# A change to a kernel

A Trainium2 kernel in raw Bass. Each change is traced through the code before it is run; then its result is given, and at the end why.

## The inputs

From the reference program:

~~~python
kernel_name = 'mk_conv_attn_hybrid_d4_conv_nchw1024_r4_e5d30c'
~~~

The reference program's inputs, by name, type and shape:

~~~text
x: float32 [8, 256, 16, 16]
L0_conv_theta_w: float32 [128, 256]
L0_conv_theta_b: float32 [128]
L0_conv_phi_w: float32 [128, 256]
L0_conv_phi_b: float32 [128]
L0_conv_g_w: float32 [128, 256]
L0_conv_g_b: float32 [128]
L0_conv_wz_w: float32 [256, 128]
L0_conv_wz_b: float32 [256]
L0_conv_bn_gamma: float32 [256]
L0_conv_bn_beta: float32 [256]
L1_conv_w1: float32 [64, 256, 1, 1]
L1_conv_peg_w: float32 [64, 1, 3, 3]
L1_conv_peg_b: float32 [64]
L1_conv_w2: float32 [64, 64, 3, 3]
L1_conv_w3: float32 [256, 64, 1, 1]
L1_conv_bn1_g: float32 [64]
L1_conv_bn1_b: float32 [64]
L1_conv_bn1_m: float32 [64]
L1_conv_bn1_v: float32 [64]
L1_conv_bn2_g: float32 [64]
L1_conv_bn2_b: float32 [64]
L1_conv_bn2_m: float32 [64]
L1_conv_bn2_v: float32 [64]
L1_conv_bn3_g: float32 [256]
L1_conv_bn3_b: float32 [256]
L1_conv_bn3_m: float32 [256]
L1_conv_bn3_v: float32 [256]
L2_attn_w_in: float32 [256, 768]
L2_attn_b_in: float32 [768]
L2_attn_w_out: float32 [256, 256]
L2_attn_b_out: float32 [256]
L2_ffn_weight: float32 [256, 256]
L3_attn_w_q: float32 [256, 256]
L3_attn_w_k: float32 [256, 256]
L3_attn_w_v: float32 [256, 256]
L3_attn_w_o: float32 [256, 256]
L3_ffn_We: float32 [8, 256, 256]
L3_ffn_be: float32 [8, 256]
L3_ffn_Wr: float32 [8, 256]
L3_ffn_br: float32 [8]
L3_ffn_Wo: float32 [256, 256]
L3_ffn_bo: float32 [256]
~~~

## The kernel

This version passes the check below. Parts that the changes do not touch are left out, as marked.

~~~python
from contextlib import ExitStack
import concourse.bass as bass
from concourse import mybir
F32 = mybir.dt.float32
BF16 = mybir.dt.bfloat16
I32 = mybir.dt.int32
ALU = mybir.AluOpType
ACT = mybir.ActivationFunctionType
AX = mybir.AxisListType
P = 128
BATCH, CH, IMG = 8, 256, 16
PIX = IMG * IMG
TOK = BATCH * PIX
NC2 = CH // P
INTER = 128
POOLED = PIX // 4
QUART = TOK // 4
WID = 64
PAD = IMG + 2
HEADS, DH = 16, 16
GROUPS = 4
EXPERTS = 8
SLOT = 32
QMAX = 2.0 ** 15 - 1.0
MIN_ABS = 1e-12
ROUND_1 = 1.5 * 2.0 ** 23
ROUND_256 = 1.5 * 2.0 ** 31
SQRT2 = 1.4142135
EPS = 1e-5
MASKED = -1e30
QUARTERS = (2, 0, 3, 1)
def columns(*fields):
    at, out = 0, {}
    for name, width in fields:
        out[name] = (at, width)
        at += width
    return out, at
FIX, FIX_N = columns(("ident", P), ("ones", P), ("stack", P), ("tie", 2 * EXPERTS),
                     ("low_half", 1), ("half_sign", 1), ("half_shift", 1), ("minus_half", 2))
FIXB, FIXB_N = columns(("ident", P), ("tri0", 4 * P), ("tri1", 2 * P))
# ... lines 41 to 45 left out
QUANT = W1["peg_b"][0]
WT, WT_N = columns(("in0", NC2 * 3 * CH), ("out0", NC2 * CH), ("in1", NC2 * 3 * CH), ("out1", NC2 * CH),
                   ("tern", NC2 * CH), ("bv0", CH), ("bo0", CH), ("bq0", NC2), ("bk0", NC2))
WM, WM_N = columns(("We", NC2 * EXPERTS * CH), ("Wr", NC2 * EXPERTS), ("Wo", NC2 * CH), ("be", CH), ("bo", NC2),
                   ("br", 2 * EXPERTS))
UNITS = 3 * GROUPS
RING = 6
OUT_LEAD = 0
BODY = 12
PT_RING = 9
STACKS = 3
LAG = 6
PARTS_OF_MAX = 2
Q_PARTS = (0, 0, 1, 1, 0, 2)
K_PARTS = (0, 1, 0, 1, 2, 0)
STACK = DH * len(Q_PARTS)
MAX_ROWS = PARTS_OF_MAX * HEADS // GROUPS
MAX_AT, BIAS_AT = STACK, STACK + MAX_ROWS
BIAS_ROWS = 6
def attention():
    out = [("S", u, u) for u in range(UNITS)]
    out += [("MS", g, 3 * g + 2) for g in range(GROUPS)]
    out += [("M", g, 3 * g + 4) for g in range(GROUPS)]
    out += [("X", u, u + LAG) for u in range(UNITS)]
    for g in range(GROUPS):
        last = 3 * (g | 1) + LAG
        out += [("O0", g, last + 4), ("O1", g, last + 4), ("OX", g, last + 6)]
    return out
LONG = ("V", "PR", "FF", "E")
FLOW = {
# ... lines 76 to 87 left out
AHEAD = {1: 6, 2: 12}
NORM_AHEAD = {1: {"LNa": 9, "LNb": 10}, 2: {"LNa": 15, "LNb": 16}}
BODIES = [(0, b) for b in range(BATCH)] + [(2, b) for b in range(BATCH)]
def body(stage, batch):
    return BODIES.index((stage - stage % 2, batch))
# ... lines 93 to 107 left out
JOBS = ("S", "M", "X", "OX", "T", "Q", "K", "V", "AT", "PR", "FF", "R", "GT", "GB", "E", "CT")
SETTLED = {"LNa": 2, "MS": 1, "OX": 1, "R": 1, "RT": 3, "E": 1}
def settled(piece):
    return SETTLED.get(piece[0], 0) + (piece[0] == "RT" and piece[3] == 3)
# ... lines 112 to 128 left out
    def __init__(self):
        self.bank, self.after, self.total = {}, {}, {}
        jobs = 0
        for p in in_order("tensor"):
            if p[0] in JOBS:
                self.bank[p] = jobs % RING
                jobs += 1
            self.add(p, [(name, k) for name, k in signals(p, self.bank.get(p)) if name.startswith("bank")])
        for p in in_order("others"):
            self.add(p, [(name, k) for name, k in signals(p, self.bank.get(p)) if not name.startswith("bank")])
    def add(self, piece, signalled):
        for name, k in signalled:
            self.total[name] = self.total.get(name, 0) + k
            self.after[piece, name] = self.total[name]
COUNTS = Counts()
def build(nc, x_in, fix_in, fixb_in, bias_in, w0_in, w1_in, wt_in, wm_in, parts_dram, out):
    ctx = ExitStack()
    with ctx:
        def sb(name, shape, dt=F32, c=ctx):
            return c.enter_context(nc.sbuf_tensor(name, shape, dt))
        def sem(name):
            return ctx.enter_context(nc.semaphore(name))
        ps = ctx.enter_context(nc.psum_tensor("ps", [P, 8, 512], F32))
# ... lines 152 to 155 left out
        X = sb("X", [P, 2 * BATCH, CH])
        def F(name, lo=0, n=None):
            at, w = FIX[name]
            return fix[:, at + lo:at + lo + (w - lo if n is None else n)]
        def FB(name, lo=0, n=None):
            at, w = FIXB[name]
            return fixb[:, at + lo:at + lo + (w - lo if n is None else n)]
        def T(name, lo=0, n=None):
            at, w = WT[name]
            return wt[:, at + lo:at + lo + (w - lo if n is None else n)]
        def M(name, lo=0, n=None):
            at, w = WM[name]
            return wm[:, at + lo:at + lo + (w - lo if n is None else n)]
# ... lines 169 to 179 left out
        folded = sem("folded")
        with ExitStack() as c1:
            def eb(name, shape, dt=F32):
                return sb(name, shape, dt, c1)
# ... lines 184 to 221 left out
            x2 = z
            turned_we = (xp[:, 0, :], xp[:, 1, :], ph[:, :])
            turned_be = pool_w[:, 0, 0:NC2 * EXPERTS]
            TURN_BANK = (2, 3, 4, 6, 7, 0, 6, 3)
            FOLD_BANK = (5, 2, 0, 1, 2, 4, 5, 6)
            BE_TURN_BANK, BE_FOLD_BANK = 4, 5
            def expert(e):
                return M("We").rearrange("p (c n) -> p c n", c=NC2)[:, :, e * CH:(e + 1) * CH]
            def A0(name, lo_=0, n=None):
                a_, w_ = W0[name]
                return w0[:, a_ + lo_:a_ + lo_ + (w_ - lo_ if n is None else n)]
            def A1(name, lo_=0, n=None):
                a_, w_ = W1[name]
                return w1[:, a_ + lo_:a_ + lo_ + (w_ - lo_ if n is None else n)]
            cols = iter(range(112))
            def col(n=1):
                c = [next(cols) for _ in range(n)]
                return small[:, c[0]:c[0] + n]
# ... lines 240 to 256 left out
            fold_turned = sem("fold_turned")
            fold_turned_out = sem("fold_turned_out")
            fold_done = sem("fold_done")
# ... lines 260 to 273 left out
            y_done = sem("y_done")
            y_out = sem("y_out")
            z_done = sem("z_done")
            z_out = sem("z_out")
            z_var = sem("z_var")
            z_pow = sem("z_pow")
            z_affine = sem("z_affine")
            z_scaled = sem("z_scaled")
# ... lines 282 to 290 left out
            scale_ready = sem("scale_ready")
# ... lines 292 to 316 left out
            def _(pool):
# ... lines 318 to 324 left out
                def z_deviation(o):
                    pool.wait_ge(z_var, o + 1)
                    pool.tensor_tensor(z_rstd[:, o:o + 1], z_ve[:, o:o + 1], F("minus_half", 0, 1), ALU.pow)\
                        .then_inc(z_pow, 1)
                def add_x(o, n):
                    q = QUARTERS[n]
                    pool.wait_ge(z_scaled, 4 * o + n + 1)
                    x_ = x1[:, o, q * QUART:(q + 1) * QUART]
                    pool.tensor_tensor(x_, x_, xc[:, o, q * QUART:(q + 1) * QUART], ALU.add).then_inc(x1_by_pool, 1)
                z_deviation(0)
                add_x(0, 0)
# ... lines 336 to 340 left out
            def _(pe):
                def turn_expert(e):
                    for hh in range(NC2):
                        for c in range(NC2):
                            mm = pe.transpose(ps[:, TURN_BANK[e], hh * CH + c * P:hh * CH + (c + 1) * P],
                                              expert(e)[:, c, hh * P:(hh + 1) * P], F("ident"))
                    mm.then_inc(fold_turned, 1)
                def fold_expert(e):
                    pe.wait_ge(fold_turned_out, e + 1)
                    for c in range(NC2):
                        for hh in range(NC2):
                            mm = pe.matmul(ps[:, FOLD_BANK[e], c * CH:(c + 1) * CH],
                                           turned_we[e % 3][:, hh * CH + c * P:hh * CH + (c + 1) * P],
                                           M("Wo", hh * CH, CH), start=(hh == 0), stop=(hh == 1))
                    mm.then_inc(fold_done, 1)
                pe.wait_ge(w0_loaded, 16)
                for q in range(4):
# ... lines 358 to 387 left out
                for p in range(4):
# ... lines 389 to 391 left out
                    if p % 2:
                        mm.then_inc(turned, 1)
                pe.wait_ge(fold_turned_out, 3)
                pe.wait_ge(folded, 2)
                for hb in range(2):
                    pe.wait_ge(turned_out_act if hb else turned_out_dve, 1)
# ... lines 398 to 408 left out
                for o in range(NC2):
                    for q in range(4):
                        if o == 0 and q == 2:
                            pe.wait_ge(folded, 3)
                        if o == 0 and q == 3:
                            pe.wait_ge(tern_scaled, 1)
                        pe.matmul(ps[:, (6 + 4 * o + q) % 8, :], A0("wz", o * P, P), ys[:, q * QUART:(q + 1) * QUART],
                                  start=True, stop=True).then_inc(z_done, 1)
                def all_max(k, ready):
                    pe.wait_ge(max_ready, ready)
                    pe.matmul(ps[:, 7, 0:P], gmax[k].broadcast_to([P, P]), F("ident"), start=True, stop=True)\
                      .then_inc(max_rows, 1)
                for e in range(3, 6):
                    pe.wait_ge(z_out, e - 2)
                    turn_expert(e)
                pe.wait_ge(z_out, 4)
                fold_expert(3)
                pe.wait_ge(z_out, 5)
                fold_expert(4)
                pe.wait_ge(z_out, 8)
                turn_expert(6)
                turn_expert(7)
                fold_expert(5)
                fold_expert(6)
                all_max(0, 1)
                fold_expert(7)
                pe.wait_ge(folded, 6)
                for c in range(NC2):
                    mm = pe.transpose(ps[:, BE_TURN_BANK, c * EXPERTS:(c + 1) * EXPERTS],
                                      M("be", c * P, P)[0:EXPERTS, :], F("ident")[0:EXPERTS, 0:EXPERTS])
                mm.then_inc(fold_turned, 1)
                pe.wait_ge(wq_ready, 1)
                for q in range(4):
                    pe.wait_ge(parts_ready, q + 1)
                    if q == 0:
                        pe.wait_ge(folded, 7)
                        pe.wait_ge(fold_turned_out, 8)
                    k = 0
                    for part in (hi, lo):
                        for c in range(NC2):
                            o = c * TOK + q * QUART
                            mm = pe.matmul(ps[:, q, :], w1q[:, c, :], part[:, o:o + QUART], start=(k == 0), stop=(k == 3))
                            k += 1
                    mm.then_inc(conv_done, 1)
                pe.wait_ge(fold_turned_out, 9)
                for c in range(NC2):
                    mm = pe.matmul(ps[0:EXPERTS, BE_FOLD_BANK, 0:CH], turned_be[:, c * EXPERTS:(c + 1) * EXPERTS],
                                   M("Wo", c * CH, CH), start=(c == 0), stop=(c == 1))
                mm.then_inc(fold_done, 1)
                all_max(1, 2)
                pe.wait_ge(folded, 9)
                for k, (src, wgt) in enumerate(((hp1, dwq), (hp2, w2q))):
                    for q in range(4):
                        pe.wait_ge(parts_ready, 4 + 4 * k + q + 1)
                        for tap in range(9):
                            dy, dx = divmod(tap, 3)
                            mm = pe.matmul(ps[:, 4 * (1 - k) + q, :], wgt[:, tap, :],
                                           src[:, 2 * q:2 * q + 2, dy:dy + IMG, dx:dx + IMG],
                                           start=(tap == 0), stop=(tap == 8))
                        mm.then_inc(conv_done, 1)
                    all_max(2 + k, 3 + k)
                for q in range(4):
                    pe.wait_ge(parts_ready, 12 + q + 1)
                    for o in range(NC2):
                        n = 2 * q + o
                        pe.matmul(ps[:, (4 + n) % 8, :], w3q[:, o * P:(o + 1) * P], hq3[:, q * QUART:(q + 1) * QUART],
                                  start=True, stop=True).then_inc(conv_done, 1)
                for n in range(8):
                    pe.wait_ge(x2_ready, 2 * (n // 2) + 2)
# ... lines 478 to 484 left out
            def _(act):
                def expert_turned(e):
                    act.wait_ge(fold_turned, e + 1)
                    act.activation(turned_we[e % 3], ps[:, TURN_BANK[e], :], ACT.Copy).then_inc(fold_turned_out, 1)
                def expert_folded(e):
                    act.wait_ge(fold_done, e + 1)
                    act.activation(expert(e), ps[:, FOLD_BANK[e], :].rearrange("p (c n) -> p c n", c=NC2),
                                   ACT.Copy).then_inc(folded, 1)
                act.wait_ge(w0_loaded, 16)
                for q in range(4):
                    act.wait_ge(theta_done, q + 1)
                    act.activation(th[:, q * QUART:(q + 1) * QUART], ps[:, q, :], ACT.Identity,
                                   bias=A0("theta_b")).then_inc(theta_out, 1)
                act.wait_ge(phi_done, 1)
                act.activation(ph[:, :], ps[:, 4, :], ACT.Identity, bias=A0("phi_b")).then_inc(phi_out, 1)
                act.wait_ge(w1_loaded, 16)
                act.activation(qsign[:], w1[:, 0:QUANT], ACT.Sign).then_inc(signs, 1)
# ... lines 502 to 504 left out
                act.activation(sc[:].rearrange("p n b m -> p (n b m)"), sc[:].rearrange("p n b m -> p (n b m)"), ACT.Exp,
                               scale=float(INTER) ** -0.5).then_inc(exped, 1)
                expert_turned(2)
                expert_folded(0)
                expert_folded(1)
                act.wait_ge(turned, 2)
                act.activation(at[:, 2:4, :].rearrange("p a n -> p (a n)"), ps[:, 1, :], ACT.Copy).then_inc(turned_out_act, 1)
                yb = ys[:, :].rearrange("p (h k r n) -> p h r k n", h=2, k=2, r=2)
                for hb in range(2):
                    act.wait_ge(y_done, hb + 1)
                    for par in range(2):
                        act.activation(yb[:, hb, par], ps[:, 2 + 2 * par + hb, :].rearrange("p (k n) -> p k n", k=2),
                                       ACT.Copy).then_inc(y_out, 1)
                def z_to_sbuf(o, q):
                    act.wait_ge(z_done, 4 * o + q + 1)
                    act.activation(z[:, o, q * QUART:(q + 1) * QUART], ps[:, (6 + 4 * o + q) % 8, :], ACT.Identity,
                                   bias=A0("wz_b", o, 1)).then_inc(z_out, 1)
                def scale_z(o, n):
                    sl = slice(QUARTERS[n] * QUART, (QUARTERS[n] + 1) * QUART)
                    act.wait_ge(z_affine, o + 1)
                    act.activation(x1[:, o, sl], z[:, o, sl], ACT.Identity, scale=z_a[:, o:o + 1],
                                   bias=z_b[:, o:o + 1]).then_inc(z_scaled, 1)
                expert_folded(2)
                for q in range(4):
                    z_to_sbuf(0, q)
                z_to_sbuf(1, 0)
                z_to_sbuf(1, 1)
                scale_z(0, 0)
                z_to_sbuf(1, 2)
                z_to_sbuf(1, 3)
                scale_z(0, 1)
                scale_z(0, 2)
                scale_z(0, 3)
                expert_turned(3)
                expert_turned(4)
                for n in range(4):
                    scale_z(1, n)
                expert_turned(5)
                expert_folded(3)
                expert_folded(4)
                expert_turned(6)
                expert_turned(7)
                expert_folded(5)
                expert_folded(6)
                act.wait_ge(scale_ready, 1)
                for q in range(4):
                    sl = slice(q * QUART, (q + 1) * QUART)
                    act.activation(r256[:, :, sl], x1[:, :, sl], ACT.Copy, bias=ROUND_256, scale=isc[0]).then_inc(rounded, 1)
                    act.activation(r1[:, :, sl], x1[:, :, sl], ACT.Copy, bias=ROUND_1, scale=isc[0]).then_inc(rounded, 1)
                expert_folded(7)
                act.wait_ge(fold_turned, 9)
                act.activation(turned_be, ps[:, BE_TURN_BANK, 0:NC2 * EXPERTS], ACT.Copy).then_inc(fold_turned_out, 1)
                act.wait_ge(fold_done, 9)
                act.activation(M("be")[0:EXPERTS, :], ps[0:EXPERTS, BE_FOLD_BANK, 0:CH], ACT.Copy).then_inc(folded, 1)
                for k in range(1, 4):
                    act.wait_ge(scale_ready, k + 1)
                    for q in range(4):
                        sl = slice(q * QUART, (q + 1) * QUART)
                        src = ps[:, q, :] if k == 1 else h[:, sl]
                        act.activation(n256[:, sl], src, ACT.Copy, bias=ROUND_256, scale=fac[k]).then_inc(rounded, 1)
                        act.activation(n1[:, sl], src, ACT.Copy, bias=ROUND_1, scale=facn[k]).then_inc(rounded, 1)
                    if k < 3:
                        for q in range(4):
                            sl = slice(q * QUART, (q + 1) * QUART)
                            act.wait_ge(conv_done, 4 * k + q + 1)
                            act.activation(h[:, sl], ps[:, 4 * (2 - k) + q, :], ACT.Relu, bias=bnb[k - 1],
                                           scale=aff_a[k - 1]).then_inc(relu_out, 1)
                for q in range(4):
                    sl = slice(q * QUART, (q + 1) * QUART)
                    for o in range(NC2):
                        act.wait_ge(res_added, 2 * q + o + 1)
                        act.activation(x2[:, o, sl], pre[:, o, sl], ACT.Relu, bias=bnb[2][:, o:o + 1]).then_inc(x2_ready, 1)
                for n in range(0, 8, 2):
                    act.wait_ge(tok_done, n + 1)
                    act.activation(X[:, 2 * n:2 * n + 2, :].rearrange("p a n -> p (a n)"), ps[:, (4 + n) % 8, :],
                                   ACT.Copy).then_inc(tok_out_act, 1)
            @block.vector
            def _(dve):
                steps = [0]
                def settle(ins):
                    steps[0] += 1
                    ins.then_inc(dve_done, 1)
                    dve.wait_ge(dve_done, steps[0])
# ... lines 588 to 607 left out
                dve.tensor_tensor(gt[:], ps[:, 5, :].rearrange("p (a n) -> p a n", a=4),
                                  A0("g_b").unsqueeze(1).broadcast_to([P, 4, INTER]), ALU.add).then_inc(g_out, 1)
                dve.wait_ge(signs, 1)
                dve.wait_ge(fix_loaded, 16)
                def quantised(name, dst):
                    a_, n_ = W1[name]
                    m_, s_ = qbits[:, a_:a_ + n_], qsign[:, a_:a_ + n_]
                    return dve.tensor_tensor(dst, m_, s_, ALU.mult)
# ... lines 616 to 623 left out
                settle(dve.tensor_reduce(sc_max[:], s_ps, AX.X, ALU.max))
                dve.tensor_tensor(sc3, s_ps, sc_max[:].unsqueeze(2).broadcast_to(wide), ALU.subtract).then_inc(shifted, 1)
                dve.wait_ge(exped, 1)
                settle(dve.tensor_reduce(sc_sum[:], sc3, AX.X, ALU.add))
                settle(dve.reciprocal(sc_inv[:], sc_sum[:]))
                dve.tensor_tensor(sc3, sc3, sc_inv[:].unsqueeze(2).broadcast_to(wide), ALU.mult).then_inc(weights_ready, 1)
                for tap in range(9):
                    op = dve.tensor_scalar(dwq[:, tap, :], F("stack"), pegq[:, tap:tap + 1], None, ALU.mult)
# ... lines 632 to 634 left out
                for k, v_ in enumerate(("v1", "v2", "v3")):
                    dve.tensor_scalar(inv_ve[k], A1(v_), EPS, None, ALU.add).then_inc(bn_ve, 1)
                dve.wait_ge(bn_pow, 3)
                for k in range(3):
# ... lines 639 to 649 left out
                dve.tensor_reduce(tern_sum[:], T("tern"), AX.X, ALU.add, apply_absolute_value=True)\
# ... lines 651 to 653 left out
                   .then_inc(tern_scaled, 1)
                dve.wait_ge(tern_scaled, 1)
                settle(dve.reciprocal(tern_inv, tern_scale))
                settle(dve.tensor_scalar(T("tern"), T("tern"), tern_inv, ROUND_1, ALU.mult, ALU.add))
                settle(dve.tensor_scalar(T("tern"), T("tern"), ROUND_1, -1.0, ALU.subtract, ALU.max))
                settle(dve.tensor_scalar(T("tern"), T("tern"), 1.0, tern_scale, ALU.min, ALU.mult))
                def stats_of(o, quarters):
                    for q in quarters:
                        dve.wait_ge(z_out, 4 * o + q + 1)
                        op = dve.bn_stats(zst[:, o, q, :], z[:, o, q * QUART:(q + 1) * QUART])
                    return op
                def variance(o):
                    settle(dve.bn_aggr(zmv[:, o, :], zst[:, o].rearrange("p a n -> p (a n)")))
                    dve.tensor_scalar(z_ve[:, o:o + 1], zmv[:, o, 1:2], EPS, None, ALU.add).then_inc(z_var, 1)
                def affine_z(o):
                    c = slice(o, o + 1)
                    dve.wait_ge(z_pow, o + 1)
                    settle(dve.tensor_tensor(z_a[:, c], z_rstd[:, c], A0("gamma", o, 1), ALU.mult))
                    settle(dve.tensor_tensor(z_t[:, c], z_a[:, c], zmv[:, o, 0:1], ALU.mult))
                    dve.tensor_tensor(z_b[:, c], A0("beta", o, 1), z_t[:, c], ALU.subtract).then_inc(z_affine, 1)
                def add_x(o, n):
                    q = QUARTERS[n]
                    dve.wait_ge(z_scaled, 4 * o + n + 1)
                    x_ = x1[:, o, q * QUART:(q + 1) * QUART]
                    settle(dve.tensor_tensor(x_, x_, xc[:, o, q * QUART:(q + 1) * QUART], ALU.add))
                def max_x(o, n):
                    q = QUARTERS[n]
                    if n % 2 == 0:
                        dve.wait_ge(x1_by_pool, 2 * o + n // 2 + 1)
                    return dve.tensor_reduce(maxes[0][:, 4 * o + n:4 * o + n + 1], x1[:, o, q * QUART:(q + 1) * QUART],
                                             AX.X, ALU.max, apply_absolute_value=True)
                settle(stats_of(0, range(4)))
                variance(0)
                stats_of(1, range(2))
                affine_z(0)
                settle(stats_of(1, range(2, 4)))
                variance(1)
                max_x(0, 0)
                affine_z(1)
# ... lines 693 to 701 left out
                def scale_of(k, n, acc_scale=None):
                    dve.wait_ge(max_rows, k + 1)
                    settle(dve.tensor_reduce(top[k], ps[:, 7, 0:P], AX.X, ALU.max))
                    if acc_scale is not None:
                        settle(dve.tensor_tensor(scl[k], top[k], acc_scale, ALU.mult))
                        settle(dve.tensor_scalar(scl[k], scl[k], MIN_ABS, 1.0 / QMAX, ALU.max, ALU.mult))
                    else:
                        settle(dve.tensor_scalar(scl[k], top[k], MIN_ABS, 1.0 / QMAX, ALU.max, ALU.mult))
                    settle(dve.reciprocal(isc[k], scl[k]))
                    if acc_scale is not None:
                        settle(dve.tensor_tensor(fac[k], isc[k], acc_scale, ALU.mult))
                    dve.tensor_tensor(facn[k], fac[k], F("low_half"), ALU.mult).then_inc(scale_ready, 1)
                def affine_of(k):
                    if k == 3:
                        settle(dve.tensor_scalar(aff_a[2], inv_g[2], scl[k], None, ALU.mult))
                    else:
                        settle(dve.tensor_tensor(aff_a[k - 1], inv_g[k - 1], scl[k], ALU.mult))
                settle(last_max)
                dve.tensor_reduce(gmax[0], maxes[0], AX.X, ALU.max).then_inc(max_ready, 1)
                scale_of(0, 1)
                hi3 = hi.rearrange("p (c n) -> p c n", c=NC2)
                lo3 = lo.rearrange("p (c n) -> p c n", c=NC2)
                for q in range(4):
# ... lines 725 to 728 left out
                    dve.scalar_tensor_tensor(lo3[:, :, sl], r1[:, :, sl], ROUND_1, hi3[:, :, sl],
                                             ALU.subtract, ALU.subtract).then_inc(parts_ready, 1)
                dve.wait_ge(padded_zero, 2)
                for k in range(1, 4):
# ... lines 733 to 739 left out
                            dve.wait_ge(relu_out, 4 * (k - 2) + q + 1)
                            op = dve.tensor_reduce(maxes[k][:, q:q + 1], h[:, sl], AX.X, ALU.max,
                                                   apply_absolute_value=True)
                    settle(op)
                    dve.tensor_reduce(gmax[k], maxes[k], AX.X, ALU.max).then_inc(max_ready, 1)
                    scale_of(k, 1, scl[0] if k == 1 else None)
                    affine_of(k)
                    for q in range(4):
# ... lines 748 to 752 left out
                        if k == 3:
                            dve.tensor_tensor(hq3[:, sl], n1[:, sl], n256[:, sl], ALU.add).then_inc(parts_ready, 1)
                        else:
                            dst = (hp1 if k == 1 else hp2)[:, 2 * q:2 * q + 2, 1:1 + IMG, 1:1 + IMG]
                            shape = "p (b h w) -> p b h w"
                            dve.tensor_tensor(dst, n1[:, sl].rearrange(shape, b=2, h=IMG),
                                              n256[:, sl].rearrange(shape, b=2, h=IMG), ALU.add).then_inc(parts_ready, 1)
                for q in range(4):
                    sl = slice(q * QUART, (q + 1) * QUART)
                    for o in range(NC2):
                        n = 2 * q + o
                        dve.wait_ge(conv_done, 12 + n + 1)
                        dve.scalar_tensor_tensor(pre[:, o, sl], ps[:, (4 + n) % 8, :], aff_a[2][:, o:o + 1], x1[:, o, sl],
                                                 ALU.mult, ALU.add).then_inc(res_added, 1)
                for n in range(1, 8, 2):
                    dve.wait_ge(tok_done, n + 1)
                    dve.tensor_copy(X[:, 2 * n:2 * n + 2, :].rearrange("p a n -> p (a n)"), ps[:, (4 + n) % 8, :])\
                       .then_inc(tok_out_dve, 1)
        with ExitStack() as c2:
            def lb(name, shape, dt=F32):
                return sb(name, shape, dt, c2)
# ... lines 774 to 786 left out
            QS = lb("QS", [P, STACKS, HEADS, PIX], BF16)
            KS = lb("KS", [P, STACKS, HEADS, PIX], BF16)
            V = lb("V", [P, STACKS, 2, HEADS, SLOT])
            nmax = lb("nmax", [P, 2, GROUPS, 2, 4])
            nparts = lb("nparts", [P, 2, 2, P], BF16)
            PT = lb("PT", [P, PT_RING, 512])
            OT = lb("OT", [P, 2, PIX])
# ... lines 794 to 808 left out
            def wait(eng, name, piece, less=0):
                value = COUNTS.after.get((piece, name)) if piece else None
                if value is not None and value - less > asked.get((id(eng), name), 0):
                    asked[id(eng), name] = value - less
                    eng.wait_ge(sems[name], value - less)
            def bank_number(piece):
                if piece is None:
                    return None
                return 6 + piece[3] % 2 if piece[0] == "O1" else COUNTS.bank.get(piece)
            def full(eng, piece):
                wait(eng, f"bank_full{bank_number(piece)}", piece)
            def drained(eng, piece, less=0):
                wait(eng, f"bank_drained{bank_number(piece)}", piece, less)
            def bank(piece):
                return ps[:, COUNTS.bank[piece], :]
            def drain(piece):
                return sems[f"bank_drained{COUNTS.bank[piece]}"]
            def flat(ap):
                return ap.rearrange("p a n -> p (a n)")
            def which(stage):
                return stage % 2
            def normT(stage, batch):
                return xnT3[:, batch % 2] if stage == 3 else xnT[:, which(stage)]
            def before(piece, by=1):
                return piece[0], piece[1], piece[2] - by, piece[3]
            def previous(kind, stage, batch, n, by=1):
                at = body(stage, batch) - by
                if at < 0:
                    return None
                s, b = BODIES[at]
                return kind, s + stage % 2, b, n
            def stack(stage, batch):
                return body(stage, batch) % STACKS
            def earlier_unit(kind, stage, batch, n, by, per):
                return previous(kind, stage, batch, (n - by) % per, (by - n + per - 1) // per)
            def pt_slot(piece, unit):
                return (UNITS * body(*piece[1:3]) + unit) % PT_RING
            def rows_of(stage):
                return slice(0, BIAS_AT + (BIAS_ROWS if stage == 0 else 0))
# ... lines 848 to 912 left out
                def turn4(src):
                    for c in range(NC2):
                        for t in range(2):
                            mm = pe.transpose(d[:, c * PIX + t * P:c * PIX + (t + 1) * P],
                                              src[:, t, c * P:(c + 1) * P], F("ident"))
                    return mm
                def rows(w, src):
                    for o in range(NC2):
                        for c in range(NC2):
                            mm = pe.matmul(d[:, o * PIX:(o + 1) * PIX], w[:, c, o], src[:, c, :],
                                           start=(c == 0), stop=(c == 1))
                    return mm
                def toks(w, wstep, w_at, src, width=CH):
                    for t in range(2):
                        for c in range(NC2):
                            mm = pe.matmul(d[:, t * width:(t + 1) * width], src[:, c, t * P:(t + 1) * P],
                                           w[:, c * wstep + w_at:c * wstep + w_at + width],
                                           start=(c == 0), stop=(c == 1))
                    return mm
# ... lines 932 to 1047 left out
            def turn_by_dim(act, m):
                by_head = T(("in0", "in1")[m]).rearrange("p (c k o h d) -> p c k o h d", c=NC2, k=3, o=NC2, h=P // DH)
                for k, scale in enumerate((DH ** -0.5, 1.0)):
                    for o in range(NC2):
                        act.activation(by_dim[:, m, k, :, o].rearrange("p c (d h) -> p c d h", d=DH),
                                       by_head[:, :, k, o].rearrange("p c h d -> p c d h"),
                                       ACT.Copy, scale=scale).then_inc(turned_by_dim, 1)
# ... lines 1055 to 1057 left out
                def copy_out(dst):
                    act.activation(dst, bank(piece), ACT.Copy).then_inc(drain(piece), 1)
# ... lines 1060 to 1114 left out
            def pt_free(eng, piece):
                earlier = earlier_unit("X", *piece[1:], PT_RING, UNITS)
                if earlier:
                    full(eng, ("O1", *earlier[1:3], earlier[3] // 3))
# ... lines 1119 to 1122 left out
                def settle(ins):
                    local[0] += 1
                    ins.then_inc(sems["dve_step"], 1)
                    wait(dve, "dve_step", piece, settled(piece) - local[0])
                def rows_of_x():
                    return xt[:, par] if stage == 3 else X[:, 2 * batch:2 * batch + 2, :]
# ... lines 1129 to 1167 left out
                    dve.tensor_tensor(chosen[rows, :], FB("ident", MAX_AT, half)[rows, :],
                                      FB("ident", MAX_AT + half, half)[rows, :], ALU.add).then_inc(sems["own_rows"], 1)
# ... lines 1170 to 1221 left out
                def wide(v):
                    return v.unsqueeze(2).broadcast_to([P, 2, EXPERTS])
                def first_largest(D, one):
                    settle(dve.scalar_tensor_tensor(C, D, 0.0, F("tie").rearrange("p (t e) -> p t e", t=2),
                                                    ALU.is_equal, ALU.mult))
                    settle(dve.tensor_reduce(m, C, AX.X, ALU.max))
                    settle(dve.tensor_tensor(one, C, wide(m), ALU.is_equal))
# ... lines 1229 to 1272 left out
                def _(sp):
                    for k, stacks in enumerate((QS, KS)):
                        for par in range(STACKS):
                            sp.dma_start(stacks[BIAS_AT:BIAS_AT + BIAS_ROWS, par], bias_in[:, k].bitcast(BF16))\
                              .then_inc(bias_loaded, 16)
                    for piece in in_order("others"):
                        sync_piece(sp, piece)
                    sp.wait_ge(sems["out_stored"], COUNTS.total["out_stored"])
                @block.gpsimd
                def _(pool):
                    for piece in in_order("others"):
                        pool_piece(pool, piece)
                @block.tensor
                def _(pe):
                    pe.wait_ge(prepared, 1)
                    both = WT["bq0"][0]
                    pe.matmul(ps[:, 7, 0:2 * NC2], ident_by_dim[:], wt[:, both:both + 2 * NC2], start=True, stop=True)\
                      .then_inc(bias_turned, 1)
                    for piece in in_order("tensor"):
                        tensor_piece(pe, piece)
                @block.scalar
                def _(act):
                    act.wait_ge(wt_loaded, 16)
                    turn_by_dim(act, 0)
                    act.wait_ge(prepared, 3)
                    for piece in in_order("others"):
                        scalar_piece(act, piece)
                @block.vector
                def _(dve):
                    dve.wait_ge(wt_loaded, 16)
                    dve.tensor_copy(ident_by_dim[:].rearrange("p (d h) -> p d h", d=DH),
                                    F("ident").rearrange("p (h d) -> p d h", d=DH)).then_inc(prepared, 1)
                    dve.wait_ge(bias_turned, 1)
                    dve.tensor_scalar(qk_bias[:, 0], ps[:, 7, 0:NC2], DH ** -0.5, None, ALU.mult).then_inc(prepared, 1)
                    dve.tensor_copy(qk_bias[:, 1], ps[:, 7, NC2:2 * NC2]).then_inc(prepared, 1)
                    dve.wait_ge(prepared, 3)
                    for piece in in_order("others"):
                        vector_piece(dve, piece)
def bf16_bits(np, v):
    u = np.ascontiguousarray(v, np.float32).view(np.uint32)
    return ((u + 0x7FFF + (u >> 16 & 1)) >> 16).astype(np.uint16)
def _fixed(np):
    fix = np.zeros((P, FIX_N), np.float32)
    def put(name, v):
        a, n = FIX[name]
        fix[:, a:a + n] = v
# ... lines 1319 to 1323 left out
    put("tie", np.tile(EXPERTS - np.arange(EXPERTS), 2)[None, :])
# ... lines 1325 to 1329 left out
    def putb(name, v):
        a, n = FIXB[name]
        fb[:v.shape[0], a:a + n] = v
    tri = np.where(r[None, :] <= r[:, None], 0.0, MASKED)
    putb("ident", np.eye(P))
    putb("tri0", np.tile(tri, (1, 4)))
    putb("tri1", np.tile(tri, (1, 2)))
    def parts(v):
        out, v = [], np.asarray(v, np.float32)
        for _ in range(3):
            h = (bf16_bits(np, v).astype(np.uint32) << 16).view(np.float32)
            out.append(h)
            v = v - h
        return np.stack(out)
# ... lines 1344 to 1347 left out
    bias = np.zeros((BIAS_ROWS, 2, HEADS, PIX), np.float32)
# ... lines 1349 to 1351 left out
def kernel(**inputs):
# ... lines 1353 to 1358 left out
    def chunks(w):
        return w.reshape(-1, P, w.shape[1]).transpose(1, 0, 2).reshape(P, -1)
    def cols(vec):
        return vec.reshape(-1, P).T
    def twice(a):
        return np.concatenate([a, a], 0)
    def pack(layout, total, **parts):
        buf = np.zeros((P, total), f32)
        for name, a in parts.items():
            at, n = layout[name]
            buf[:, at:at + n] = a
        return buf
# ... lines 1371 to 1391 left out
    be = np.zeros((P, CH), f32)
    be[:EXPERTS] = v["L3_ffn_be"]
    wm = pack(WM, WM_N, We=chunks(v["L3_ffn_We"].transpose(2, 0, 1).reshape(CH, EXPERTS * CH)),
              Wr=chunks(v["L3_ffn_Wr"].T), Wo=chunks(v["L3_ffn_Wo"].T), be=be, bo=cols(v["L3_ffn_bo"]),
              br=np.tile(v["L3_ffn_br"], 2)[None, :])
    fix, fixb, bias = _fixed(np)
# ... lines 1398 to 1401 left out
    args = [nc.dram_tensor(n, a.shape, _mybir.dt.from_np(a.dtype), kind="ExternalInput").ap() for n, a in arrays.items()]
    parts_dram = nc.dram_tensor("parts_dram", (2, 3, CH, PIX), _mybir.dt.bfloat16, kind="Internal").ap()
    out = nc.dram_tensor("out_dram", (OUT_LEAD + BATCH, CH, PIX), _mybir.dt.float32, kind="ExternalOutput").ap()
# ... lines 1405 to 1408 left out
~~~

## The check

Each version is built for the chip and then run in the instruction-level simulator with its race detector on. The run must end, and the outputs must be finite and agree with the reference within bounds. A version can fail by a data race, a semaphore race, a deadlock, NaN or inf, wrong values, a read of memory that it has not written, or a refusal by the build. The simulator fills memory that was never written with NaN and refuses most reads of bytes that still belong to an earlier tile. The race detector takes semaphore waits and drains, with what follows from them, as order. Queue order serves between TensorE's matmuls and transposes, except in the row-tile case below; on another engine it does not order a compute instruction's write after an earlier compute instruction's read, whatever the distance. It also counts as data races, when nothing orders them, two engines on one PSUM bank and 32-partition quadrant, reads included; two matmuls from different row tiles of one tiling mode into one bank and quadrant; and two Pool instructions in which different Q7 cores both read or both write the same 16 partitions, the cores being counted from each operand's start partition. A wait on an engine's compute instruction covers its earlier compute instructions. Most reads of SBUF or PSUM bytes last written under another tensor's name are refused, padding included.

## Change 1, to the kernel above

~~~diff
--- before.py
+++ after.py
@@ -222,9 +222,10 @@
             x2 = z
             turned_we = (xp[:, 0, :], xp[:, 1, :], ph[:, :])
             turned_be = pool_w[:, 0, 0:NC2 * EXPERTS]
-            TURN_BANK = (2, 3, 4, 6, 7, 0, 6, 3)
-            FOLD_BANK = (5, 2, 0, 1, 2, 4, 5, 6)
-            BE_TURN_BANK, BE_FOLD_BANK = 4, 5
+            TURN_BANK = (2, 3, 4, 0, 6, 1, 6, 7)
+            FOLD_BANK = (5, 2, 0, 4, 5, 3, 6, 4)
+            FOLD_ORDER = (0, 1, 2, 3, 4, 6, 7, 5)
+            BE_TURN_BANK, BE_FOLD_BANK = 5, 2
             def expert(e):
                 return M("We").rearrange("p (c n) -> p c n", c=NC2)[:, :, e * CH:(e + 1) * CH]
             def A0(name, lo_=0, n=None):
@@ -274,7 +275,7 @@
             y_done = sem("y_done")
             y_out = sem("y_out")
             z_done = sem("z_done")
-            z_out = sem("z_out")
+            facn_ready = sem("facn_ready")
             z_var = sem("z_var")
             z_pow = sem("z_pow")
             z_affine = sem("z_affine")
@@ -419,30 +420,19 @@
                     pe.matmul(ps[:, 7, 0:P], gmax[k].broadcast_to([P, P]), F("ident"), start=True, stop=True)\
                       .then_inc(max_rows, 1)
                 for e in range(3, 6):
-                    pe.wait_ge(z_out, e - 2)
+                    pe.wait_ge(z_scaled, e - 2)
                     turn_expert(e)
-                pe.wait_ge(z_out, 4)
+                pe.wait_ge(z_scaled, 8)
+                all_max(0, 1)
                 fold_expert(3)
-                pe.wait_ge(z_out, 5)
                 fold_expert(4)
-                pe.wait_ge(z_out, 8)
+                pe.wait_ge(fold_turned_out, 5)
                 turn_expert(6)
-                turn_expert(7)
-                fold_expert(5)
-                fold_expert(6)
-                all_max(0, 1)
-                fold_expert(7)
-                pe.wait_ge(folded, 6)
-                for c in range(NC2):
-                    mm = pe.transpose(ps[:, BE_TURN_BANK, c * EXPERTS:(c + 1) * EXPERTS],
-                                      M("be", c * P, P)[0:EXPERTS, :], F("ident")[0:EXPERTS, 0:EXPERTS])
-                mm.then_inc(fold_turned, 1)
                 pe.wait_ge(wq_ready, 1)
                 for q in range(4):
                     pe.wait_ge(parts_ready, q + 1)
                     if q == 0:
-                        pe.wait_ge(folded, 7)
-                        pe.wait_ge(fold_turned_out, 8)
+                        pe.wait_ge(fold_turned_out, 6)
                     k = 0
                     for part in (hi, lo):
                         for c in range(NC2):
@@ -450,16 +440,17 @@
                             mm = pe.matmul(ps[:, q, :], w1q[:, c, :], part[:, o:o + QUART], start=(k == 0), stop=(k == 3))
                             k += 1
                     mm.then_inc(conv_done, 1)
-                pe.wait_ge(fold_turned_out, 9)
-                for c in range(NC2):
-                    mm = pe.matmul(ps[0:EXPERTS, BE_FOLD_BANK, 0:CH], turned_be[:, c * EXPERTS:(c + 1) * EXPERTS],
-                                   M("Wo", c * CH, CH), start=(c == 0), stop=(c == 1))
-                mm.then_inc(fold_done, 1)
                 all_max(1, 2)
-                pe.wait_ge(folded, 9)
+                pe.wait_ge(folded, 4)
+                fold_expert(6)
+                pe.wait_ge(scale_ready, 2)
+                turn_expert(7)
                 for k, (src, wgt) in enumerate(((hp1, dwq), (hp2, w2q))):
                     for q in range(4):
                         pe.wait_ge(parts_ready, 4 + 4 * k + q + 1)
+                        if k == 0:
+                            pe.wait_ge(folded, min(4 + q, 6))
+                            pe.wait_ge(fold_turned_out, 8 if q == 3 else 7)
                         for tap in range(9):
                             dy, dx = divmod(tap, 3)
                             mm = pe.matmul(ps[:, 4 * (1 - k) + q, :], wgt[:, tap, :],
@@ -467,10 +458,27 @@
                                            start=(tap == 0), stop=(tap == 8))
                         mm.then_inc(conv_done, 1)
                     all_max(2 + k, 3 + k)
+                    if k == 0:
+                        fold_expert(7)
+                        for c in range(NC2):
+                            mm = pe.transpose(ps[:, BE_TURN_BANK, c * EXPERTS:(c + 1) * EXPERTS],
+                                              M("be", c * P, P)[0:EXPERTS, :], F("ident")[0:EXPERTS, 0:EXPERTS])
+                        mm.then_inc(fold_turned, 1)
+                    else:
+                        fold_expert(5)
+                        pe.wait_ge(fold_turned_out, 9)
+                        for c in range(NC2):
+                            mm = pe.matmul(ps[0:EXPERTS, BE_FOLD_BANK, 0:CH], turned_be[:, c * EXPERTS:(c + 1) * EXPERTS],
+                                           M("Wo", c * CH, CH), start=(c == 0), stop=(c == 1))
+                        mm.then_inc(fold_done, 1)
                 for q in range(4):
                     pe.wait_ge(parts_ready, 12 + q + 1)
                     for o in range(NC2):
                         n = 2 * q + o
+                        if n == 0:
+                            pe.wait_ge(folded, 7)
+                        if n == 6:
+                            pe.wait_ge(folded, 9)
                         pe.matmul(ps[:, (4 + n) % 8, :], w3q[:, o * P:(o + 1) * P], hq3[:, q * QUART:(q + 1) * QUART],
                                   start=True, stop=True).then_inc(conv_done, 1)
                 for n in range(8):
@@ -487,7 +495,7 @@
                     act.wait_ge(fold_turned, e + 1)
                     act.activation(turned_we[e % 3], ps[:, TURN_BANK[e], :], ACT.Copy).then_inc(fold_turned_out, 1)
                 def expert_folded(e):
-                    act.wait_ge(fold_done, e + 1)
+                    act.wait_ge(fold_done, FOLD_ORDER.index(e) + 1)
                     act.activation(expert(e), ps[:, FOLD_BANK[e], :].rearrange("p (c n) -> p c n", c=NC2),
                                    ACT.Copy).then_inc(folded, 1)
                 act.wait_ge(w0_loaded, 16)
@@ -515,54 +523,45 @@
                     for par in range(2):
                         act.activation(yb[:, hb, par], ps[:, 2 + 2 * par + hb, :].rearrange("p (k n) -> p k n", k=2),
                                        ACT.Copy).then_inc(y_out, 1)
-                def z_to_sbuf(o, q):
-                    act.wait_ge(z_done, 4 * o + q + 1)
-                    act.activation(z[:, o, q * QUART:(q + 1) * QUART], ps[:, (6 + 4 * o + q) % 8, :], ACT.Identity,
-                                   bias=A0("wz_b", o, 1)).then_inc(z_out, 1)
                 def scale_z(o, n):
                     sl = slice(QUARTERS[n] * QUART, (QUARTERS[n] + 1) * QUART)
                     act.wait_ge(z_affine, o + 1)
-                    act.activation(x1[:, o, sl], z[:, o, sl], ACT.Identity, scale=z_a[:, o:o + 1],
+                    act.activation(x1[:, o, sl], ps[:, (6 + 4 * o + QUARTERS[n]) % 8, :], ACT.Identity, scale=z_a[:, o:o + 1],
                                    bias=z_b[:, o:o + 1]).then_inc(z_scaled, 1)
                 expert_folded(2)
-                for q in range(4):
-                    z_to_sbuf(0, q)
-                z_to_sbuf(1, 0)
-                z_to_sbuf(1, 1)
-                scale_z(0, 0)
-                z_to_sbuf(1, 2)
-                z_to_sbuf(1, 3)
-                scale_z(0, 1)
-                scale_z(0, 2)
-                scale_z(0, 3)
-                expert_turned(3)
-                expert_turned(4)
-                for n in range(4):
-                    scale_z(1, n)
-                expert_turned(5)
-                expert_folded(3)
-                expert_folded(4)
-                expert_turned(6)
-                expert_turned(7)
-                expert_folded(5)
-                expert_folded(6)
+                for o in range(NC2):
+                    for n in range(4):
+                        scale_z(o, n)
+                for e in range(3, 6):
+                    expert_turned(e)
                 act.wait_ge(scale_ready, 1)
                 for q in range(4):
                     sl = slice(q * QUART, (q + 1) * QUART)
                     act.activation(r256[:, :, sl], x1[:, :, sl], ACT.Copy, bias=ROUND_256, scale=isc[0]).then_inc(rounded, 1)
                     act.activation(r1[:, :, sl], x1[:, :, sl], ACT.Copy, bias=ROUND_1, scale=isc[0]).then_inc(rounded, 1)
-                expert_folded(7)
-                act.wait_ge(fold_turned, 9)
-                act.activation(turned_be, ps[:, BE_TURN_BANK, 0:NC2 * EXPERTS], ACT.Copy).then_inc(fold_turned_out, 1)
-                act.wait_ge(fold_done, 9)
-                act.activation(M("be")[0:EXPERTS, :], ps[0:EXPERTS, BE_FOLD_BANK, 0:CH], ACT.Copy).then_inc(folded, 1)
+                expert_folded(3)
+                expert_folded(4)
+                expert_turned(6)
                 for k in range(1, 4):
                     act.wait_ge(scale_ready, k + 1)
                     for q in range(4):
                         sl = slice(q * QUART, (q + 1) * QUART)
                         src = ps[:, q, :] if k == 1 else h[:, sl]
                         act.activation(n256[:, sl], src, ACT.Copy, bias=ROUND_256, scale=fac[k]).then_inc(rounded, 1)
+                        if q == 0:
+                            act.wait_ge(facn_ready, k)
                         act.activation(n1[:, sl], src, ACT.Copy, bias=ROUND_1, scale=facn[k]).then_inc(rounded, 1)
+                    if k == 1:
+                        expert_folded(6)
+                        expert_turned(7)
+                    if k == 2:
+                        expert_folded(7)
+                        act.wait_ge(fold_turned, 9)
+                        act.activation(turned_be, ps[:, BE_TURN_BANK, 0:NC2 * EXPERTS], ACT.Copy).then_inc(fold_turned_out, 1)
+                    if k == 3:
+                        expert_folded(5)
+                        act.wait_ge(fold_done, 9)
+                        act.activation(M("be")[0:EXPERTS, :], ps[0:EXPERTS, BE_FOLD_BANK, 0:CH], ACT.Copy).then_inc(folded, 1)
                     if k < 3:
                         for q in range(4):
                             sl = slice(q * QUART, (q + 1) * QUART)
@@ -654,23 +653,23 @@
                    .then_inc(tern_scaled, 1)
                 dve.wait_ge(tern_scaled, 1)
                 settle(dve.reciprocal(tern_inv, tern_scale))
-                settle(dve.tensor_scalar(T("tern"), T("tern"), tern_inv, ROUND_1, ALU.mult, ALU.add))
-                settle(dve.tensor_scalar(T("tern"), T("tern"), ROUND_1, -1.0, ALU.subtract, ALU.max))
-                settle(dve.tensor_scalar(T("tern"), T("tern"), 1.0, tern_scale, ALU.min, ALU.mult))
                 def stats_of(o, quarters):
                     for q in quarters:
-                        dve.wait_ge(z_out, 4 * o + q + 1)
-                        op = dve.bn_stats(zst[:, o, q, :], z[:, o, q * QUART:(q + 1) * QUART])
+                        dve.wait_ge(z_done, 4 * o + q + 1)
+                        op = dve.bn_stats(zst[:, o, q, :], ps[:, (6 + 4 * o + q) % 8, :])
                     return op
                 def variance(o):
                     settle(dve.bn_aggr(zmv[:, o, :], zst[:, o].rearrange("p a n -> p (a n)")))
                     dve.tensor_scalar(z_ve[:, o:o + 1], zmv[:, o, 1:2], EPS, None, ALU.add).then_inc(z_var, 1)
                 def affine_z(o):
                     c = slice(o, o + 1)
+                    bias = A0("wz_b", o, 1)
+                    settle(dve.tensor_tensor(z_t[:, c], zmv[:, o, 0:1], bias, ALU.add))
+                    settle(dve.tensor_tensor(z_t[:, c], bias, z_t[:, c], ALU.subtract))
                     dve.wait_ge(z_pow, o + 1)
                     settle(dve.tensor_tensor(z_a[:, c], z_rstd[:, c], A0("gamma", o, 1), ALU.mult))
-                    settle(dve.tensor_tensor(z_t[:, c], z_a[:, c], zmv[:, o, 0:1], ALU.mult))
-                    dve.tensor_tensor(z_b[:, c], A0("beta", o, 1), z_t[:, c], ALU.subtract).then_inc(z_affine, 1)
+                    dve.scalar_tensor_tensor(z_b[:, c], z_t[:, c], z_a[:, c], A0("beta", o, 1), ALU.mult, ALU.add)\
+                       .then_inc(z_affine, 1)
                 def add_x(o, n):
                     q = QUARTERS[n]
                     dve.wait_ge(z_scaled, 4 * o + n + 1)
@@ -707,10 +706,14 @@
                         settle(dve.tensor_scalar(scl[k], scl[k], MIN_ABS, 1.0 / QMAX, ALU.max, ALU.mult))
                     else:
                         settle(dve.tensor_scalar(scl[k], top[k], MIN_ABS, 1.0 / QMAX, ALU.max, ALU.mult))
-                    settle(dve.reciprocal(isc[k], scl[k]))
                     if acc_scale is not None:
-                        settle(dve.tensor_tensor(fac[k], isc[k], acc_scale, ALU.mult))
-                    dve.tensor_tensor(facn[k], fac[k], F("low_half"), ALU.mult).then_inc(scale_ready, 1)
+                        settle(dve.reciprocal(isc[k], scl[k]))
+                        dve.tensor_tensor(fac[k], isc[k], acc_scale, ALU.mult).then_inc(scale_ready, 1)
+                    else:
+                        dve.reciprocal(isc[k], scl[k]).then_inc(scale_ready, 1)
+                    if k:
+                        dve.wait_ge(scale_ready, k + 1)
+                        dve.tensor_tensor(facn[k], fac[k], F("low_half"), ALU.mult).then_inc(facn_ready, 1)
                 def affine_of(k):
                     if k == 3:
                         settle(dve.tensor_scalar(aff_a[2], inv_g[2], scl[k], None, ALU.mult))
@@ -740,6 +743,10 @@
                             dve.wait_ge(relu_out, 4 * (k - 2) + q + 1)
                             op = dve.tensor_reduce(maxes[k][:, q:q + 1], h[:, sl], AX.X, ALU.max,
                                                    apply_absolute_value=True)
+                        if k == 2 and q == 0:
+                            settle(dve.tensor_scalar(T("tern"), T("tern"), tern_inv, ROUND_1, ALU.mult, ALU.add))
+                            settle(dve.tensor_scalar(T("tern"), T("tern"), ROUND_1, -1.0, ALU.subtract, ALU.max))
+                            settle(dve.tensor_scalar(T("tern"), T("tern"), 1.0, tern_scale, ALU.min, ALU.mult))
                     settle(op)
                     dve.tensor_reduce(gmax[k], maxes[k], AX.X, ALU.max).then_inc(max_ready, 1)
                     scale_of(k, 1, scl[0] if k == 1 else None)
~~~

### Trace

1. The hunks in order, without judgement.
- Bank tables: turns 3 to 7 now use 0, 6, 1, 6, 7. Folds 3 to 7 use 4, 5, 3, 6, 4. `FOLD_ORDER` is new, and the be banks become 5 and 2.
- `z_out` is removed and `facn_ready` added.
- PE: turns 3 to 5 wait on `z_scaled`. `all_max(0, 1)` moves before fold 3. Folds 6, 7, 5 and the be work move between and after the convolutions.
- PE `hp1` and `hq3` loops get `folded` and `fold_turned_out` waits.
- ACT: `expert_folded` waits by `FOLD_ORDER`; `z_to_sbuf` is gone; `scale_z` reads PSUM; the expert copies move into the k loop.
- DVE: `bn_stats` reads PSUM, `affine_z` has a new formula, `scale_of` signals earlier, and the `tern` arithmetic moves to k == 2, q == 0.

2. Can PE overwrite a z bank still being read? Banks `(6 + 4 * o + q) % 8` are 6, 7, 0, 1 for o=0 and 2, 3, 4, 5 for o=1. `scale_z` with QUARTERS 2, 0, 3, 1 reads 0, 6, 1, 7, then 4, 2, 5, 3. Turn 3 writes bank 0 at `z_scaled` >= 1, turn 4 bank 6 at >= 2, turn 5 bank 1 at >= 3. Each value is the read of exactly that bank.

3. DVE also reads those banks. `scale_z(0, n)` waits `z_affine` 1, issued after `settle(stats_of(0, range(4)))`, so the DVE reads of 6, 7, 0, 1 have ended. While ACT reads these, DVE runs `stats_of(1, range(2, 4))` on banks 4 and 5, which are different banks. `scale_z(1, n)` waits `z_affine` 2, after the settled stats of o=1. PE turns inherit this order through `z_scaled`.

4. Is z complete before `bn_stats`? `dve.wait_ge(z_done, 4 * o + q + 1)` names that matmul, and the source is 512 fp32, one bank. A VectorE read of PSUM is permitted by the Trainium skill's PSUM page.

5. Is the new affine correct? The source lacks `wz_b`. The first step gives z_t = mean + bias, the second bias - (mean + bias), the last z_t * a + beta. Applied to raw z this equals a*(raw + bias) + beta - a*(mean + bias). The variance is unaffected by a bias. Each DVE dependence passes a `settle`; `z_a` is settled before `scalar_tensor_tensor`, and the pool result is waited by `z_pow`.

6. Could the pool, DVE and ACT chain stick? ACT `scale_z(0,0)` needs `z_affine` 1, which needs `z_done` 6 and `z_pow` 1. DVE `max_x(0, 0)` needs the pool add after `z_scaled` 1. Only then comes `affine_z(1)`. Nothing in it needs a turn. The pool tail is left out, but the `z_scaled` numbering 4*o+n+1 is unchanged.

7. `all_max(0, 1)` writes bank 7 after `z_scaled` >= 8, hence after `scale_z(0, 3)`. Fold 3 to bank 4 and fold 4 to bank 5 come under the same wait. Turn 6 writes bank 6 after `fold_turned_out` 5, the read by `expert_turned(4)`.

8. Conv 1 writes banks 0 to 3. `fold_turned_out` 6 covers the reads of bank 0 (turn 3) and bank 1 (turn 5); 2 and 3 are clear by `z_scaled` 8. `all_max(1, 2)` rewrites bank 7 after `max_ready` 2, behind the DVE read in `scale_of(0)`.

9. Fold 6 writes bank 6. Its own `pe.wait_ge(fold_turned_out, e + 1)` is 7, the copy of turn 6 out of that bank. Turn 7 writes bank 7 after `scale_ready` 2, which follows the settled `top[1]` reduction.

10. The `hp1` convolution writes 4 + q. q=0: bank 4, fold 3, `folded` >= 4. q=1: bank 5, fold 4, `folded` >= 5. q=2: bank 6, fold 6, `folded` >= 6; the ACT order 0,1,2,3,4,6 makes fold 6 the sixth. q=3: bank 7, `fold_turned_out` 8. ACT reaches these after its k=1 rounding, which needs only `scale_ready` 2 and `facn_ready` 1, so no cycle.

11. Fold 7 to bank 4 and be turn to bank 5: the `relu` reads of 4 to 7 are finished, since DVE waits `relu_out` before `max_ready` 3, which `all_max(2, 3)` waits. Fold 5 to bank 3 and be fold to bank 2 come after `all_max(3, 4)`, behind the relu reads of 0 to 3 likewise. ACT at k == 2 blocks on fold 7 and `fold_turned` 9; PE issues both before the `hp2` loop, so its relu is not needed for them.

12. The 1x1 convolutions: n=0 bank 4 waits `folded` 7, which is fold 7. n=1 bank 5 is behind the earlier `fold_turned_out` 9. n=2 bank 6 was cleared by relu. n=3 bank 7 is behind `parts_ready`, after `scale_of(3)`. n=4 and 5 use 0 and 1, relu-cleared. n=6 bank 2 waits `folded` 9, n=7 bank 3 was fold 5, count 8. ACT reaches both at k == 3 after its rounding, needing no `hq3` matmul.

13. Do the `turned_we` slots get overwritten early? Slot 0 takes expert 6 after `expert_folded(3)`; slot 1 takes 7 after `expert_folded(4)`; slot 2 keeps 5 until its late fold. `fold_done` counts are 1 to 5, then 6 for expert 6, 7 for 7, 8 for 5, 9 for be. All increments come from PE in order. These buffers (`xp`, `ph`) now live longer; whether another name shares their bytes lies in left-out lines 184 to 221. The printed lines show no such alias.

14. `scale_of`: k=0 signals on `isc[0]`, the only operand of the first rounding. For k>0 ACT reads `fac[k]` after `scale_ready` k+1, and `facn[k]` after `facn_ready` k. DVE waits its own `scale_ready` before reading `fac[k]`. With `acc_scale` None, `fac[k]` is not written separately, but the old code also multiplied it straight after settling `isc[k]`; its definition is left out.

15. `tern`: `tern_inv` is settled early, and the three steps are settled at k == 2. The token matmuls that read `tern` (hidden) come on PE behind its waits for `x2_ready`, which follows `res_added` from DVE, so the weights are complete. `op` of q=0 is replaced by that of q=3 before `settle(op)`.

16. Removed `z_out`: every printed wait is replaced. A wait in an unprinted part cannot be excluded. `z` is no longer written by `z_to_sbuf`; as `x2` it is written by the relu.

17. Weighing: no printed line gives a race, cycle or wrong count. The riskiest new access is the shared PSUM reading of z by DVE and ACT with PE turning experts into those banks; `act.wait_ge(z_affine, o + 1)` and `pe.wait_ge(z_scaled, e - 2)` close it. The residual risk is a hidden alias of the longer-lived buffers. The forecast is a pass.

Verdict before the run: it passes the check (chance of passing: 85 in 100).

### Result

The version passed the check. It also gave the right result on a Trainium2 chip.

## Why change 1 passed

A near version failed with a data race:

~~~text
PsumBankConflict: PSUM bank conflict (core 0): DVE READ(ps) and the earlier Activation READ(ps) both use PSUM bank 6, partitions 0-31, and nothing orders them: the earlier instruction is Activation instruction #19 and engine DVE is only synchronized with Activation instructions through #17.
Prior Instruction I-466 : ACT Activation wait:S[z_done]>=1 out=[dt.float32@z_set:[[4096, 128], [1, 512]]] in=[dt.float32@ps_set+3072:[[4096, 128], [1, 512]], dt.float32@w0_set+1154:[[1160, 128], [1, 1]], 1, 0] func=ActivationFunctionType.Identity  update:S[z_out]++1
[cut]
~~~

From that version to this one (the hunks that bear on the fault; 3 others are left out):

~~~diff
--- before.py
+++ after.py
@@ -422,14 +420,12 @@
                     pe.matmul(ps[:, 7, 0:P], gmax[k].broadcast_to([P, P]), F("ident"), start=True, stop=True)\
                       .then_inc(max_rows, 1)
-                for e, n in ((3, 1), (4, 3), (5, 4)):
-                    pe.wait_ge(z_out, n)
-                    pe.wait_ge(z_seen, n)
+                for e in range(3, 6):
+                    pe.wait_ge(z_scaled, e - 2)
                     turn_expert(e)
-                pe.wait_ge(z_out, 8)
-                pe.wait_ge(z_seen, 8)
+                pe.wait_ge(z_scaled, 8)
                 all_max(0, 1)
                 fold_expert(3)
                 fold_expert(4)
-                pe.wait_ge(fold_turned_out, 4)
+                pe.wait_ge(fold_turned_out, 5)
                 turn_expert(6)
                 pe.wait_ge(wq_ready, 1)
@@ -528,26 +524,13 @@
                         act.activation(yb[:, hb, par], ps[:, 2 + 2 * par + hb, :].rearrange("p (k n) -> p k n", k=2),
                                        ACT.Copy).then_inc(y_out, 1)
-                def z_to_sbuf(o, q):
-                    act.wait_ge(z_done, 4 * o + q + 1)
-                    act.activation(z[:, o, q * QUART:(q + 1) * QUART], ps[:, (6 + 4 * o + q) % 8, :], ACT.Identity,
-                                   bias=A0("wz_b", o, 1)).then_inc(z_out, 1)
                 def scale_z(o, n):
                     sl = slice(QUARTERS[n] * QUART, (QUARTERS[n] + 1) * QUART)
                     act.wait_ge(z_affine, o + 1)
-                    act.activation(x1[:, o, sl], z[:, o, sl], ACT.Identity, scale=z_a[:, o:o + 1],
+                    act.activation(x1[:, o, sl], ps[:, (6 + 4 * o + QUARTERS[n]) % 8, :], ACT.Identity, scale=z_a[:, o:o + 1],
                                    bias=z_b[:, o:o + 1]).then_inc(z_scaled, 1)
                 expert_folded(2)
-                for q in range(4):
-                    z_to_sbuf(0, q)
-                z_to_sbuf(1, 0)
-                z_to_sbuf(1, 1)
-                scale_z(0, 0)
-                z_to_sbuf(1, 2)
-                z_to_sbuf(1, 3)
-                scale_z(0, 1)
-                scale_z(0, 2)
-                scale_z(0, 3)
-                for n in range(4):
-                    scale_z(1, n)
+                for o in range(NC2):
+                    for n in range(4):
+                        scale_z(o, n)
                 for e in range(3, 6):
                     expert_turned(e)
@@ -671,13 +654,9 @@
                 dve.wait_ge(tern_scaled, 1)
                 settle(dve.reciprocal(tern_inv, tern_scale))
-                settle(dve.tensor_scalar(T("tern"), T("tern"), tern_inv, ROUND_1, ALU.mult, ALU.add))
-                settle(dve.tensor_scalar(T("tern"), T("tern"), ROUND_1, -1.0, ALU.subtract, ALU.max))
-                settle(dve.tensor_scalar(T("tern"), T("tern"), 1.0, tern_scale, ALU.min, ALU.mult))
                 def stats_of(o, quarters):
                     for q in quarters:
                         dve.wait_ge(z_done, 4 * o + q + 1)
                         op = dve.bn_stats(zst[:, o, q, :], ps[:, (6 + 4 * o + q) % 8, :])
-                        op.then_inc(z_seen, 1)
-                    dve.wait_ge(z_seen, 4 * o + q + 1)
+                    return op
                 def variance(o):
                     settle(dve.bn_aggr(zmv[:, o, :], zst[:, o].rearrange("p a n -> p (a n)")))
@@ -685,8 +664,11 @@
                 def affine_z(o):
                     c = slice(o, o + 1)
+                    bias = A0("wz_b", o, 1)
+                    settle(dve.tensor_tensor(z_t[:, c], zmv[:, o, 0:1], bias, ALU.add))
+                    settle(dve.tensor_tensor(z_t[:, c], bias, z_t[:, c], ALU.subtract))
                     dve.wait_ge(z_pow, o + 1)
                     settle(dve.tensor_tensor(z_a[:, c], z_rstd[:, c], A0("gamma", o, 1), ALU.mult))
-                    settle(dve.scalar_tensor_tensor(z_t[:, c], zmv[:, o, 0:1], A0("wz_b", o, 1), z_a[:, c], ALU.add, ALU.mult))
-                    dve.tensor_tensor(z_b[:, c], A0("beta", o, 1), z_t[:, c], ALU.subtract).then_inc(z_affine, 1)
+                    dve.scalar_tensor_tensor(z_b[:, c], z_t[:, c], z_a[:, c], A0("beta", o, 1), ALU.mult, ALU.add)\
+                       .then_inc(z_affine, 1)
                 def add_x(o, n):
                     q = QUARTERS[n]
@@ -700,9 +682,9 @@
                     return dve.tensor_reduce(maxes[0][:, 4 * o + n:4 * o + n + 1], x1[:, o, q * QUART:(q + 1) * QUART],
                                              AX.X, ALU.max, apply_absolute_value=True)
-                stats_of(0, range(4))
+                settle(stats_of(0, range(4)))
                 variance(0)
                 stats_of(1, range(2))
                 affine_z(0)
-                stats_of(1, range(2, 4))
+                settle(stats_of(1, range(2, 4)))
                 variance(1)
                 max_x(0, 0)
~~~

The risk is that z now stays in PSUM and is read by two engines. For o=0 `dve.bn_stats(zst[:, o, q, :], ps[:, (6 + 4 * o + q) % 8, :])` reads banks 6, 7, 0, 1, and `scale_z` reads the same banks on ACT. The message and the Trainium skill's PSUM page give one rule: two engines may not access one bank and quadrant together, reads included.

In the near version, `z_to_sbuf(0, 0)` on ACT waited only for `z_done` 1 and read bank 6 (`ps_set+3072`, which is 6 times 512). The first `bn_stats` waited for the same count, so nothing separated the two. The message prints the ACT instruction. It gives the other side only as a DVE read, most likely that `bn_stats`. `z_seen` told PE when DVE had finished, but did not order DVE against ACT.

This version deletes `z_to_sbuf`. ACT's only z read follows `act.wait_ge(z_affine, o + 1)`. DVE raises that count in `affine_z`, after `settle(stats_of(0, range(4)))` for o=0 and `settle(stats_of(1, range(2, 4)))` for o=1. PE then reuses the banks behind `pe.wait_ge(z_scaled, e - 2)` and `pe.wait_ge(z_scaled, 8)`, in the order 0, 6, 1 in which `scale_z` frees them.

The trace in hindsight. The forecast was right, for the right reason. Step 3 decided it, with step 2 giving the bank order, and step 17 names the deciding lines.

Step 10 is false in part: "ACT reaches these after its k=1 rounding". That holds for `expert_folded(6)` and `expert_turned(7)`. `expert_folded(3)`, `expert_folded(4)` and `expert_turned(6)` come before the k loop, after the rounding that waits for `scale_ready` 1. Step 1 is too broad in the same way when it says that the expert copies move into the k loop: those three and `expert_turned` 3 to 5 stay before it. The no-cycle conclusion stands.

Steps 13 (aliases of `xp` and `ph`), 14 (how `fac[k]` is defined without `acc_scale`), 15 (token matmuls) and 16 (unprinted `z_out` waits) leaned on left-out lines. The pass settles these for the check. The chip run gave the right result.

To carry over. When a copy out of PSUM is removed or a second engine begins to read the same bank, check that the two readers are ordered against each other and not merely both behind the matmul that filled it; then check that the next writer waits for the last reader.
